# Final-block handling in the FFN stage's sync queue: storing the end-token context rows and ordering the last context load behind them

A Trainium2 kernel in raw Bass, reviewed for correctness before it was run.

## The reference

~~~python
import numpy as np
import jax
import jax.numpy as jnp
def _softmax(x, axis=-1):
    return jax.nn.softmax(x, axis=axis)
def _gelu(x):
    return jax.nn.gelu(x, approximate=True)
def _silu(x):
    return jax.nn.silu(x)
def _sigmoid(x):
    return jax.nn.sigmoid(x)
def _layernorm(x, axis=-1, eps=1e-05):
    m = jnp.mean(x, axis=axis, keepdims=True)
    v = jnp.var(x, axis=axis, keepdims=True)
    return (x - m) / jnp.sqrt(v + eps)
def _scatter_add(tgt, idx, src, axis=0):
    return tgt.at[idx].add(src)
def _segment_sum(src, seg, n):
    return jax.ops.segment_sum(src, seg, n)
kernel_name = 'mk_vit_tower_cls_d1_tok_img4096_r4_869221'
def setup_inputs(seed: int=0):
    np.random.seed(seed)
    _w = jnp.asarray
    def _rec_inputs():
        import jax
        import jax.numpy as jnp
        _rk = jax.random.key(seed)
        x = -0.00348982 + 0.707501 * jax.random.normal(jax.random.fold_in(_rk, 1), (32, 128, 64, 2), jnp.float32)
        cls_tok = 0.02 * jax.random.normal(jax.random.fold_in(_rk, 5), (1, 1, 1024), jnp.float32)
        return (x, cls_tok)
    x, cls_tok = _rec_inputs()
    def _L0_tok_setup():
        import jax, jax.numpy as jnp
        import numpy as np
        H, N, S, CH, LEN = (128, 64, 128, 1, 1024)
        def _s4d_kernel(log_dt, C, B, inv_A_real, A_imag, L):
            dt = jnp.exp(log_dt)
            Cc = C[..., 0] + 1j * C[..., 1]
            Bc = B[..., 0] + 1j * B[..., 1]
            A = -jnp.exp(inv_A_real) + 1j * A_imag
            rep = H // A.shape[0]
            A = jnp.tile(A, (rep, 1))
            Bc = jnp.tile(Bc, (rep, 1))
            dtA = A * dt[:, None]
            Cc = Bc[None, :, :] * Cc
            Cc = Cc * (jnp.exp(dtA) - 1.0) / A
            ell = jnp.arange(L, dtype=jnp.float32)
            V = jnp.exp(dtA[:, :, None] * ell)
            K = 2.0 * jnp.einsum('chn,hnl->chl', Cc, V).real
            return K.astype(jnp.float32)
        key = jax.random.key(seed)
        k1, k2 = jax.random.split(key, 2)
        log_dt = jax.random.uniform(k1, (H,), minval=float(np.log(0.001)), maxval=float(np.log(0.1))).astype(jnp.float32)
        inv_A_real = jnp.full((S, N), float(np.log(0.5)), dtype=jnp.float32)
        A_imag = jnp.tile((np.pi * jnp.arange(N, dtype=jnp.float32))[None, :], (S, 1))
        B = jnp.stack([jnp.ones((S, N), jnp.float32), jnp.zeros((S, N), jnp.float32)], axis=-1)
        C = (jax.random.normal(k2, (CH, H, N, 2)) * 0.5 ** 0.5).astype(jnp.float32)
        return {'log_dt': log_dt, 'C': C, 'B': B, 'inv_A_real': inv_A_real, 'A_imag': A_imag, 'L': LEN}
    _L0_tok_all = _L0_tok_setup()
    _L0_tok_in = {k: v for k, v in _L0_tok_all.items() if k in ('log_dt', 'B', 'inv_A_real', 'A_imag')}
    del _L0_tok_all
    def _L0_attn_setup():
        import math
        import jax, jax.numpy as jnp
        import numpy as np
        B, T, E = (2, 512, 1024)
        H, HKV = (32, 8)
        DH = E // H
        G = H // HKV
        ROPE_THETA = 500000.0
        ROPE_FACTOR = 32.0
        HI_FREQ_FACTOR = 4.0
        LO_FREQ_FACTOR = 1.0
        ORIG_CTX = 2048
        def _rope_cos_sin(t_len):
            inv_freq = 1.0 / ROPE_THETA ** (jnp.arange(0, DH, 2, dtype=jnp.float32) / DH)
            wavelen = 2.0 * math.pi / inv_freq
            cut_lo = ORIG_CTX / HI_FREQ_FACTOR
            cut_hi = ORIG_CTX / LO_FREQ_FACTOR
            inv_freq = jnp.where(wavelen > cut_hi, inv_freq / ROPE_FACTOR, inv_freq)
            smooth = (ORIG_CTX / wavelen - LO_FREQ_FACTOR) / (HI_FREQ_FACTOR - LO_FREQ_FACTOR)
            smoothed = (1.0 - smooth) * inv_freq / ROPE_FACTOR + smooth * inv_freq
            is_medium = ~(wavelen < cut_hi) & ~(wavelen > cut_lo)
            inv_freq = jnp.where(is_medium, smoothed, inv_freq)
            pos = jnp.arange(t_len, dtype=jnp.float32)
            freqs = pos[:, None] * inv_freq[None, :]
            emb = jnp.concatenate([freqs, freqs], axis=-1)
            return (jnp.cos(emb), jnp.sin(emb))
        def _rotate_half(x):
            x1, x2 = jnp.split(x, 2, axis=-1)
            return jnp.concatenate([-x2, x1], axis=-1)
        key = jax.random.key(seed)
        kx, kq, kk, kv, ko = jax.random.split(key, 5)
        w = lambda k, shape: jax.random.normal(k, shape, jnp.float32) * 0.02
        return {'x': jax.random.normal(kx, (B, T, E), jnp.float32), 'Wq': w(kq, (E, E)), 'Wk': w(kk, (HKV * DH, E)), 'Wv': w(kv, (HKV * DH, E)), 'Wo': w(ko, (E, E))}
    _L0_attn_all = _L0_attn_setup()
    _L0_attn_in = {k: v for k, v in _L0_attn_all.items() if k in ('Wq', 'Wk', 'Wv', 'Wo')}
    del _L0_attn_all
    def _L0_ffn_setup():
        import jax, jax.numpy as jnp
        import numpy as np
        N_BITS = 8
        QMAX = float(2 ** (N_BITS - 1) - 1)
        QMIN = -QMAX - 1.0
        EPS = 1e-08
        def _fq(x, scale):
            return jnp.clip(jnp.round(x / scale), QMIN, QMAX) * scale
        def fake_quant_per_token(x):
            max_abs = jnp.max(jnp.abs(x), axis=-1, keepdims=True)
            scale = jnp.maximum(max_abs / QMAX, EPS)
            return _fq(x, scale)
        def fake_quant_per_channel(w):
            max_abs = jnp.max(jnp.abs(w), axis=1, keepdims=True)
            scale = jnp.maximum(max_abs / QMAX, EPS)
            return _fq(w, scale)
        key = jax.random.key(seed)
        kx, kw, kb = jax.random.split(key, 3)
        B, S, D_IN, D_OUT = (4, 512, 1024, 1024)
        x = jax.random.normal(kx, (B, S, D_IN), dtype=jnp.float32)
        w = jax.random.normal(kw, (D_OUT, D_IN), dtype=jnp.float32) * 0.02
        b = jax.random.normal(kb, (D_OUT,), dtype=jnp.float32) * 0.02
        return {'x': x, 'w': w, 'b': b}
    _L0_ffn_all = _L0_ffn_setup()
    _L0_ffn_in = {k: v for k, v in _L0_ffn_all.items() if k in ('w', 'b')}
    del _L0_ffn_all
    return {'x': x, 'cls_tok': cls_tok, 'L0_tok_log_dt': _L0_tok_in['log_dt'], 'L0_tok_B': _L0_tok_in['B'], 'L0_tok_inv_A_real': _L0_tok_in['inv_A_real'], 'L0_tok_A_imag': _L0_tok_in['A_imag'], 'L0_attn_Wq': _L0_attn_in['Wq'], 'L0_attn_Wk': _L0_attn_in['Wk'], 'L0_attn_Wv': _L0_attn_in['Wv'], 'L0_attn_Wo': _L0_attn_in['Wo'], 'L0_ffn_w': _L0_ffn_in['w'], 'L0_ffn_b': _L0_ffn_in['b']}
def reference(x, cls_tok, L0_tok_log_dt, L0_tok_B, L0_tok_inv_A_real, L0_tok_A_imag, L0_attn_Wq, L0_attn_Wk, L0_attn_Wv, L0_attn_Wo, L0_ffn_w, L0_ffn_b):
    import jax
    import jax.numpy as jnp
    def _L0_tok_ref(log_dt, C, B, inv_A_real, A_imag, L):
        import jax, jax.numpy as jnp
        import numpy as np
        H, N, S, CH, LEN = (128, 64, 128, 1, 1024)
        def _s4d_kernel(log_dt, C, B, inv_A_real, A_imag, L):
            dt = jnp.exp(log_dt)
            Cc = C[..., 0] + 1j * C[..., 1]
            Bc = B[..., 0] + 1j * B[..., 1]
            A = -jnp.exp(inv_A_real) + 1j * A_imag
            rep = H // A.shape[0]
            A = jnp.tile(A, (rep, 1))
            Bc = jnp.tile(Bc, (rep, 1))
            dtA = A * dt[:, None]
            Cc = Bc[None, :, :] * Cc
            Cc = Cc * (jnp.exp(dtA) - 1.0) / A
            ell = jnp.arange(L, dtype=jnp.float32)
            V = jnp.exp(dtA[:, :, None] * ell)
            K = 2.0 * jnp.einsum('chn,hnl->chl', Cc, V).real
            return K.astype(jnp.float32)
        return _s4d_kernel(log_dt, C, B, inv_A_real, A_imag, L)
    def _L0_attn_ref(x, Wq, Wk, Wv, Wo):
        import math
        import jax, jax.numpy as jnp
        import numpy as np
        B, T, E = (2, 512, 1024)
        H, HKV = (32, 8)
        DH = E // H
        G = H // HKV
        ROPE_THETA = 500000.0
        ROPE_FACTOR = 32.0
        HI_FREQ_FACTOR = 4.0
        LO_FREQ_FACTOR = 1.0
        ORIG_CTX = 2048
        def _rope_cos_sin(t_len):
            inv_freq = 1.0 / ROPE_THETA ** (jnp.arange(0, DH, 2, dtype=jnp.float32) / DH)
            wavelen = 2.0 * math.pi / inv_freq
            cut_lo = ORIG_CTX / HI_FREQ_FACTOR
            cut_hi = ORIG_CTX / LO_FREQ_FACTOR
            inv_freq = jnp.where(wavelen > cut_hi, inv_freq / ROPE_FACTOR, inv_freq)
            smooth = (ORIG_CTX / wavelen - LO_FREQ_FACTOR) / (HI_FREQ_FACTOR - LO_FREQ_FACTOR)
            smoothed = (1.0 - smooth) * inv_freq / ROPE_FACTOR + smooth * inv_freq
            is_medium = ~(wavelen < cut_hi) & ~(wavelen > cut_lo)
            inv_freq = jnp.where(is_medium, smoothed, inv_freq)
            pos = jnp.arange(t_len, dtype=jnp.float32)
            freqs = pos[:, None] * inv_freq[None, :]
            emb = jnp.concatenate([freqs, freqs], axis=-1)
            return (jnp.cos(emb), jnp.sin(emb))
        def _rotate_half(x):
            x1, x2 = jnp.split(x, 2, axis=-1)
            return jnp.concatenate([-x2, x1], axis=-1)
        b, t, _ = x.shape
        q = (x @ Wq.T).reshape(b, t, H, DH).transpose(0, 2, 1, 3)
        k = (x @ Wk.T).reshape(b, t, HKV, DH).transpose(0, 2, 1, 3)
        v = (x @ Wv.T).reshape(b, t, HKV, DH).transpose(0, 2, 1, 3)
        cos, sin = _rope_cos_sin(t)
        cos = cos.astype(x.dtype)[None, None]
        sin = sin.astype(x.dtype)[None, None]
        q = q * cos + _rotate_half(q) * sin
        k = k * cos + _rotate_half(k) * sin
        qg = q.reshape(b, HKV, G, t, DH)
        scores = jnp.einsum('bhgtd,bhkd->bhgtk', qg.astype(jnp.float32), k.astype(jnp.float32)) / math.sqrt(DH)
        causal = jnp.tril(jnp.ones((t, t), dtype=bool))
        scores = jnp.where(causal[None, None, None], scores, jnp.finfo(jnp.float32).min)
        attn = jax.nn.softmax(scores, axis=-1).astype(x.dtype)
        ctx = jnp.einsum('bhgtk,bhkd->bhgtd', attn, v)
        out = ctx.reshape(b, H, t, DH).transpose(0, 2, 1, 3).reshape(b, t, E)
        return out @ Wo.T
    def _L0_ffn_ref(x, w, b):
        import jax, jax.numpy as jnp
        import numpy as np
        N_BITS = 8
        QMAX = float(2 ** (N_BITS - 1) - 1)
        QMIN = -QMAX - 1.0
        EPS = 1e-08
        def _fq(x, scale):
            return jnp.clip(jnp.round(x / scale), QMIN, QMAX) * scale
        def fake_quant_per_token(x):
            max_abs = jnp.max(jnp.abs(x), axis=-1, keepdims=True)
            scale = jnp.maximum(max_abs / QMAX, EPS)
            return _fq(x, scale)
        def fake_quant_per_channel(w):
            max_abs = jnp.max(jnp.abs(w), axis=1, keepdims=True)
            scale = jnp.maximum(max_abs / QMAX, EPS)
            return _fq(w, scale)
        w_q = fake_quant_per_channel(w)
        x_q = fake_quant_per_token(x)
        y = jnp.einsum('bsi,oi->bso', x_q, w_q) + b
        return y
    h = _L0_tok_ref(L0_tok_log_dt, x, L0_tok_B, L0_tok_inv_A_real, L0_tok_A_imag, 1024)
    h = jnp.concatenate([jnp.broadcast_to(cls_tok, (h.shape[0], 1, h.shape[2])), h], axis=1)
    h = h + _L0_attn_ref(_layernorm(h, axis=-1), L0_attn_Wq, L0_attn_Wk, L0_attn_Wv, L0_attn_Wo)
    h = h + _L0_ffn_ref(_layernorm(h, axis=-1), L0_ffn_w, L0_ffn_b)
    return h
_drawn_inputs = setup_inputs
def setup_inputs(seed=0):
    import zlib
    import numpy as np
    out = dict(_drawn_inputs(seed))
    spreads = {'L0_tok_inv_A_real': (-0.6931471824645996, 0.2)}
    factors = {}
    for name, (base, spread) in spreads.items():
        noise = np.random.default_rng([zlib.crc32(name.encode()), seed]).standard_normal(out[name].shape)
        drawn = base * np.exp(spread * noise) if base else spread * noise
        out[name] = jnp.asarray(drawn.astype(out[name].dtype))
    for name, factor in factors.items():
        out[name] = (out[name] * factor).astype(out[name].dtype)
    return out
~~~

## The kernel before

This version passed the check below.

Parts that the change does not touch are left out, as marked.

~~~python
from contextlib import ExitStack
from dataclasses import dataclass
import math
from typing import Any
import numpy as np
import concourse.bass as bass
from concourse import mybir
F32 = mybir.dt.float32
F32R = mybir.dt.float32r
BF16 = mybir.dt.bfloat16
I32 = mybir.dt.int32
ALU = mybir.AluOpType
ACT = mybir.ActivationFunctionType
AX = mybir.AxisListType
P = 128
NB = 32
NH = 128
NS = 64
L = 1024
JB = 8
PB = L // JB
HEADS, HKV, DH = 32, 8, 32
GQ = HEADS // HKV
HALVES = HEADS // 16
EC = L // P
KV = HKV * DH
QKV = L + 2 * KV
NBLK = QKV // 512
BK = 512
MAGIC = 12582912.0
TWO_PI_DOWN = 6.2831845
PI_DOWN = 3.1415925
NEG = -1.0e30
CP, CH = 16, 8
NCP = NH // CP
SLOTS = 2 * JB + 2
C_ID, C_MASK = 0, P
C_CQ = C_MASK + P
C_SQ, C_CK, C_SK = C_CQ + DH, C_CQ + 2 * DH, C_CQ + 3 * DH
C_EK = C_CQ + 4 * DH
C_KEEP = C_EK + 2 * DH
C_IOTA, C_SWAP, C_QT = 0, PB, PB + P
C_MIX = PB + P + 8
C_ALL = C_KEEP + C_MIX
# ... lines 45 to 81 left out
def exists(tile, count):
    return not fixed(tile) or 0 <= number(tile) < count
def has_rows(tile):
    return not fixed(tile) or -1 <= number(tile) < NB
def last_rows(tile):
    return at(tile, -1)
# ... lines 88 to 93 left out
ARENA = 52080
W_BLOCK = 2 * EC * BK
MIX = (
# ... lines 97 to 110 left out
MIX_LOOP = (("yb", 8192, (2, CP, PB), F32), ("ho", 44096, (2, CH, 2 * PB), F32), ("cls_sb", 48192, (L,), F32))
WEIGHTS = tuple((f"w_{part}{b}", W_BLOCK * b + EC * BK * i, (EC, BK), F32R)
                for b in range(NBLK) for i, part in enumerate(("hi", "lo")))
RAW = (("raw2", 31808, (4, L), F32), ("raw1", 35904, (4, L), F32), ("raw0", 40000, (4, L), F32))
W_PREP = (("w_raw", 36928, (4, L), F32), ("wq", 50496, (2, L), BF16))
ATTENTION = (
# ... lines 117 to 124 left out
WO_RAW = (("wo_raw", 0, (EC, L), F32),)
FFN = (
# ... lines 127 to 135 left out
def overlaid(nc, ctx, *layouts):
    tensors = {}
    for i, layout in enumerate(layouts):
        with ExitStack() as placed:
            end = 0
            for name, first, shape, dtype in layout:
                assert first >= end and first % 8 == 0, name
                if first > end:
                    placed.enter_context(nc.sbuf_tensor(f"gap{i}_{end}", [P, first - end], F32))
                tensors[name] = placed.enter_context(nc.sbuf_tensor(name, [P] + list(shape), dtype))
                end = first + -(-columns(shape, dtype) // 8) * 8
                assert end <= ARENA, name
    ctx.enter_context(nc.sbuf_tensor("arena", [P, ARENA], F32))
    return tensors
def overlaid_banks(nc, ctx, *layouts):
    tensors = {}
    for layout in layouts:
        with ExitStack() as placed:
            for name, shape, dtype in layout:
                tensors[name] = placed.enter_context(nc.psum_tensor(name, [P] + list(shape), dtype))
    ctx.enter_context(nc.psum_tensor("banks", [P, 8, BK], F32))
# ... lines 157 to 177 left out
def mix_stage(nc, ctx, x, log_dt, B, inv_A, A_im, consts, h_dram, sbuf, psum, cst, ident_b, half_c, less_magic,
              rows_stored, products, rows_out, powers_ready, load_next):
    OUT_BANKS = 4
    S_DECAY, S_TURN = 2 * JB, 2 * JB + 1
    def sem(name):
        return ctx.enter_context(nc.semaphore("mix_" + name))
# ... lines 184 to 221 left out
    XR = NB // 4
    PAIRS = CH // 2
    R_SMALL = 3
    WARM_TURNS = 6
    G_TURNS = 2 * JB // 4
    TURNS = [("x", i) for i in range(R_SMALL)] + [("small", 0)] + [("x", i) for i in range(R_SMALL, XR)] + \
            [("swap", i) for i in range(OUT_BANKS)] + [("g", i) for i in range(G_TURNS)] + \
            [("swap", i) for i in range(OUT_BANKS, XR)]
    COPIED = [turn for turn in TURNS if turn[0] != "g"]
# ... lines 231 to 421 left out
    def vector(v):
# ... lines 423 to 427 left out
        V = nc.vector
# ... lines 429 to 543 left out
def attention_stage(nc, ctx, cls, h_dram, p_dram, ctx_dram, tail_dram, ml_dram, v0_dram, scale_dram, sbuf, psum, small_sb, cst,
                    ident_b, half_c, less_magic, h_stored, products, rows_out, powers_ready, raw_in, load_w, shared):
    XROUNDS = EC * P // BK
    STEPS = HKV
    WHOLE = P + 1
    TAIL = (-1, 1)
    def sem(name):
        return ctx.enter_context(nc.semaphore("att_" + name))
# ... lines 552 to 563 left out
    S_BANK = ps[0:4]
    C_BANK = ps[4]
    Y_BANK = ps[5]
    PROJ = [ps[6], ps[7]]
# ... lines 568 to 578 left out
    ROUNDS = [("w", i) for i in range(EC)] + [("x", i) for i in range(XROUNDS)] + \
             [("w", i) for i in range(EC, NBLK * EC)]
    R_MIX, R_ALL = EC, len(ROUNDS)
# ... lines 582 to 623 left out
    ml_stored = shared["ml_stored"]
    rest_out = shared["rest_out"]
    def group_at(t, s, lag):
        return (shifted(t, -1), s - lag) if s >= lag else (shifted(t, -2), s - lag + STEPS)
# ... lines 628 to 673 left out
    def load(eng, t):
        if not at(t, 0):
            eng.wait_ge(xn_ready, XROUNDS * (nth(t) - 1))
        eng.dma_start(hbuf[:, t[1], :], h_dram[bass.ds(number(t), 1)].rearrange("a t e -> (a t) e")
                      ).then_inc(h_loaded[t[1]], 16)
    def sync(sp, load_scales):
# ... lines 680 to 715 left out
        def body(t):
# ... lines 717 to 719 left out
            if at(t, -2):
                load_w_pair(0)
                load_w_pair(1)
                sp.dma_start(h_dram[NB, NB:P], cls.rearrange("a b e -> (a b) e").to_broadcast([P - NB, L])
                             ).then_inc(rest_out, 16)
                sp.dma_start(h_dram[NB, 0:NB], h_dram[0:NB, P - 1, :]).then_inc(rest_out, 16)
            if at(t, 0):
                turn_w(0)
# ... lines 728 to 762 left out
    def gpsimd(pool):
        G = nc.gpsimd
# ... lines 765 to 804 left out
        def body(t):
# ... lines 806 to 813 left out
            for s in range(STEPS):
                if s == 2 and exists(b, NB):
                    pool.wait_ge(v_stored, nth(b) + 1)
                    if not fixed(b) or number(b) >= 2:
                        pool.wait_ge(weighed, 2 * (number(b) - 1))
                        pool.wait_ge(v0_out, 16)
                if s == 3 and has_rows(n) and not last_rows(n):
                    pool.wait_ge(rstd_ready, nth(n) + 1)
                    pool.wait_ge(x_turned, 2 * nth(n))
                d, g = group_at(t, s, 3)
                if exists(d, NB):
                    normalise_p(d, g)
                if s == 1 and has_rows(b) and not last_rows(b):
                    rope_sum(b, 2)
                if s == 2 and has_rows(n):
                    inverse_deviation(n)
                if s == 2 and exists(b, NB):
                    move_v(b)
                if s == 3 and has_rows(n) and not last_rows(n):
                    normalise(n, 0)
                if s == 4 and has_rows(t):
# ... lines 835 to 839 left out
                if s == 4 and exists(b, NB):
                    save_q(b, 1)
                if s == 5 and has_rows(n) and not last_rows(n):
                    normalise(n, 1)
                if s == 7 and has_rows(t):
# ... lines 845 to 869 left out
    def tensor(pe, turn_wo, project_first):
        PARTS = ((xT_hi, w_hi), (xT_hi, w_lo), (xT_lo, w_hi))
        def project(t, n0, n1):
            for n in range(n0, n1):
# ... lines 874 to 877 left out
                if r == 0:
                    if not (at(t, 0) and blk == 0):
                        at_least(pe, rot_ready, q - 1)
                    if blk == 2:
# ... lines 882 to 894 left out
                x_part, w_part = PARTS[part]
                tok = 0 if blk == 0 and not last_rows(t) else 1
                mm = nc.tensor.matmul(bank[:], x_part[:, t[1], e, tok:tok + P], w_part[blk][:, e, :],
                                      start=(r == 0), stop=(r == EC * 3 - 1))
# ... lines 899 to 999 left out
    def scalar(act, copy_wo, split_first, load_wo, load_first):
# ... lines 1001 to 1042 left out
        def body(t):
            b, c, n = shifted(t, -1), shifted(t, -2), shifted(t, 1)
            for s in range(STEPS):
                if wo_rounds_at(t, s):
                    copy_wo(act, wo_rounds_at(t, s)[0])
                    copy_wo(act, wo_rounds_at(t, s)[1])
                if s == 0 and exists(shifted(t, 2), NB) and not (fixed(t) and number(t) <= 0):
                    load(act, shifted(t, 2))
                if s == 0 and exists(b, NB):
# ... lines 1052 to 1082 left out
    def vector(v, lower_wo, split_first):
        V = nc.vector
# ... lines 1085 to 1143 left out
            V.tensor_tensor(b[:, :, hd:DH], bank[:, :, 0:hd],
                            cst[rows, sin + hd:sin + DH].unsqueeze(1).to_broadcast([count, heads, hd]),
                            ALU.mult).then_inc(rot_ready, NBLK if last_rows(t) else 1)
        def part_turned(b, g):
            n = STEPS * number(b) + g
            v.wait_ge(p_ready, n + 1)
            at_least(v, p_parted[g % 2], 256 * number(b) + 64 * (g // 2))
            if at(b, 0) and g == 0:
                for i in range(2):
                    v.wait_ge(w_turned[i], 8 * EC)
            V.transpose(pB[:, g % 2].rearrange("p k h f -> p h k f"),
                        pr[:, g % 4].rearrange("p h (k f) -> p h k f", k=4)).then_inc(p_turned, 1)
        def mask(b, g):
            n = STEPS * number(b) + g
            v.wait_ge(scored, 2 * number(b) + g // 4 + 1)
            at_least(v, exp_done, n - 1)
            V.tensor_tensor(sm[:, g % 2], S_BANK[g % 4][:].rearrange("p (q k) -> p q k", q=GQ),
                            cst[:, C_MASK:C_MASK + P].unsqueeze(1).to_broadcast([P, GQ, P]),
                            ALU.add).then_inc(masked, 1)
        def row_maximum(b, g):
            n = STEPS * number(b) + g
            if g == 0 and (not fixed(b) or number(b) >= 2):
                v.wait_ge(ml_stored[b[1]], 16 * b[0])
            v.wait_ge(masked, n + 1)
            V.tensor_reduce(ml[:, b[1], 0, heads_of(g)], sm[:, g % 2], AX.X, ALU.max, negate=True
                            ).then_inc(negmax_ready, 1)
        def inverse(b, g):
            n = STEPS * number(b) + g
            v.wait_ge(exp_done, n + 1)
            at_least(v, p_ready, n - 1)
            V.reciprocal(ri[:, g % 2, :], ml[:, b[1], 1, heads_of(g)]).then_inc(inverse_ready, 1)
        def round_w(i):
            both = slice(2 * i, 2 * i + 2)
            v.wait_ge(w_in[i % 2], 16 * (i // 2 + 1))
            V.tensor_reduce(wmax[:, both], w_raw[:, 2 * (i % 2):2 * (i % 2) + 2, :], AX.X, ALU.max,
                            apply_absolute_value=True).then_inc(wmax_ready, 1)
            v.wait_ge(wmax_ready, i + 1)
            V.tensor_scalar(wsc[:, both], wmax[:, both], 1.0 / 127.0, 1e-8, ALU.mult, ALU.max).then_inc(w_scaled, 1)
            v.wait_ge(w_scaled, i + 1)
            V.reciprocal(winv[:, both], wsc[:, both]).then_inc(winv_ready, 1)
            v.wait_ge(winv_ready, i + 1)
            for u in (2 * i, 2 * i + 1):
                V.tensor_scalar(w_raw[:, u % 4, :], w_raw[:, u % 4, :], winv[:, u:u + 1], MAGIC, ALU.mult, ALU.add
                                ).then_inc(w_rounded, 1)
        def body(t):
            b, n = shifted(t, -1), shifted(t, 1)
            for s in range(STEPS):
                d, g = group_at(t, s, 3)
                if exists(d, NB):
                    inverse(d, g)
                d, g = group_at(t, s, 4)
                if exists(d, NB):
                    part_turned(d, g)
                if s == 7 and has_rows(n):
                    split_x(n, 0)
                d, g = group_at(t, s, 1)
                if exists(d, NB):
                    mask(d, g)
                    row_maximum(d, g)
                if s == 0 and has_rows(b) and not last_rows(b):
                    rotate(b, 2)
                if s == 0 and (last_rows(n) or at(n, 0)):
                    statistics(n)
                for r in rounds_at(t, s):
                    lower_round(r)
                if s == 1 and has_rows(n) and not last_rows(n) and not at(n, 0):
                    statistics(n)
                if s == 3 and has_rows(t):
                    rotate(t, 0)
                if s == 4 and last_rows(n):
                    normalise_last_rows(n)
                if s == 6 and has_rows(t) and not last_rows(t):
                    rotate(t, 1)
                if s == 7 and has_rows(n):
                    split_x(n, 1)
                i = w_round_at(t, s)
                if i is not None:
                    round_w(i)
                if s == 0 and at(t, NB):
                    split_first(v)
                if wo_rounds_at(t, s):
                    lower_wo(v, wo_rounds_at(t, s)[0])
                    lower_wo(v, wo_rounds_at(t, s)[1])
        def cls_statistics():
            v.wait_ge(cls_in, 16)
            for q in range(2):
                V.bn_stats(st[:, q, :], cls_sb[:, q * BK:(q + 1) * BK]).then_inc(cls_stats, 1)
            v.wait_ge(cls_stats, 2)
            V.bn_aggr(mv[:], st[:].rearrange("p a b -> p (a b)")).then_inc(cls_stats, 1)
            v.wait_ge(cls_stats, 3)
            V.tensor_scalar(ve[:], mv[:, 1:2], 1e-5, None, ALU.add).then_inc(cls_var_ready, 1)
        v.wait_ge(powers_ready, NCP)
        cls_statistics()
        for r in range(R_MIX):
            if r == 2:
                v.wait_ge(cls_rstd_ready, 1)
                V.tensor_scalar(xn[:], cls_sb[:], mv[:, 0:1], rstd[:], ALU.subtract, ALU.mult
                                ).then_inc(cls_xn_ready, 1)
            lower_round(r)
        iterations(v, body)
    def turn_first(pe, i):
        pe_round(pe, 2 * i)
        pe_round(pe, 2 * i + 1)
    def copy_first(act, i):
        act_round(act, 2 * i)
        act_round(act, 2 * i + 1)
    return Engines(sync, gpsimd, tensor, scalar, vector), turn_first, copy_first, load_cls, load_last_rows, x_turned, \
        scored, rope_ready, xn_ready
def ffn_stage(nc, ctx, bias, h_dram, ctx_dram, tail_dram, v0_dram, scale_dram, ml_dram, out, sbuf, psum, cst, ident_b, half_c,
              small_sb, wo_in, shared, x_turned, scored, rope_ready, xn_ready):
    NT = NB + 1
    WO_ROUNDS = 2 * EC
    PER_HALF = 3 * EC
    TURN_COUNT = 16
    def sem(name):
        return ctx.enter_context(nc.semaphore("ffn_" + name))
    wo_raw, wo_hi, wo_lo, wq8 = sbuf["wo_raw"], sbuf["wo_hi"], sbuf["wo_lo"], sbuf["wq8"]
    w_scale, bias_sb, ctx_in = sbuf["w_scale"], sbuf["bias_sb"], sbuf["ctx_in"]
    h_in = [sbuf["h_in0"], sbuf["h_in1"]]
    cT_hi, cT_lo, h1, hb, xn, xr = sbuf["cT_hi"], sbuf["cT_lo"], sbuf["h1"], sbuf["hb"], sbuf["f_xn"], sbuf["xr"]
    ya, yo, xq, xqT = sbuf["ya"], sbuf["yo"], sbuf["xq"], sbuf["xqT"]
    prod, ctx_end, c_end = sbuf["prod"], sbuf["ctx_end"], sbuf["c_end"]
    q_end, k_end, v_end = sbuf["q_end"], sbuf["k_end"], sbuf["v_end"]
    ml_end, s_end, nm_end, e_end, w_end = sbuf["ml_end"], sbuf["s_end"], sbuf["nm_end"], sbuf["e_end"], sbuf["w_end"]
    st, mv, ve, rstd, gate, xm, xs, xi = small_sb
    ident = cst[:, C_ID:C_ID + P]
    C_BANK = [psum["ffn_c0"], psum["ffn_c1"]]
    Y_BANK = [psum["ffn_y0"], psum["ffn_y1"]]
    O_BANK = [psum["ffn_o0"], psum["ffn_o1"]]
    wo_turned = sem("wo_turned")
    wo_hi_done = sem("wo_hi_done")
    wo_lo_done = sem("wo_lo_done")
    scales_in = sem("scales_in")
    bias_in = sem("bias_in")
    ctx_loaded = [sem(f"ctx_loaded{i}") for i in range(2)]
    h_loaded = [sem(f"h_loaded{i}") for i in range(2)]
    ml_in = sem("ml_in")
    c_turned = sem("c_turned")
    c_hi = sem("c_hi")
    c_lo = sem("c_lo")
    out_proj = sem("out_proj")
    resid = sem("resid")
    stats = sem("stats")
    aggr = sem("aggr")
    var_ready = sem("var_ready")
    rstd_ready = sem("rstd_ready")
    normed = sem("normed")
    max_ready = sem("max_ready")
    scale_ready = sem("scale_ready")
    inverse_ready = sem("inverse_ready")
    rounded = sem("rounded")
    xq_ready = sem("xq_ready")
    xq_turned = [sem(f"xq_turned{i}") for i in range(2)]
    dense = sem("dense")
    scaled = sem("scaled")
    biased = sem("biased")
    out_ready = sem("out_ready")
    last_ready = sem("last_ready")
    out_stored = [sem(f"out_stored{i}") for i in range(2)]
    c_end_turned = sem("c_end_turned")
    q_end_turned = sem("q_end_turned")
    end_link = sem("end_link")
    end_args = sem("end_args")
    end_exp = sem("end_exp")
    end_ready = sem("end_ready")
    weighed, masked, p_parted, p_turned = shared["weighed"], shared["masked"], shared["p_parted"], shared["p_turned"]
    ctx_ready = shared["ctx_ready"]
    ctx_stored, ctx_saved, ml_stored = shared["ctx_stored"], shared["ctx_saved"], shared["ml_stored"]
    q_saved = shared["q_saved"]
    rest_out, scales_out, v_stored = shared["rest_out"], shared["scales_out"], shared["v_stored"]
    v0_out = shared["v0_out"]
    def last_rows(t):
        return at(t, NB)
    def turned_ctx(n, r):
        return C_BANK[r][:] if last_rows(n) else ctx_in[:, n[1], r * BK:(r + 1) * BK]
    def iterations(eng, body):
        body((0, 0))
        body((0, 1))
        body((1, 0))
        body((1, 1))
        with eng.Fori(2, NB // 2 - 1) as m:
            body((m, 0))
            body((m, 1))
        for m in range(NB // 2 - 1, NB // 2 + 1):
            body((m, 0))
            body((m, 1))
        body((NB // 2 + 1, 0))
    def load_ctx(sp, n):
        if not fixed(n) or number(n) >= 2:
            sp.wait_ge(c_lo, 2 * number(n) - 2)
        if not last_rows(n):
            for half in range(2):
                sp.wait_ge(ctx_stored[half], 16 * (number(n) + 1))
        src = tail_dram if last_rows(n) else ctx_dram[bass.ds(number(n), 1)].rearrange("a t e -> (a t) e")
        sp.dma_start(ctx_in[:, n[1], :], src).then_inc(ctx_loaded[n[1]], 16)
    def load_h(sp, n):
        if not fixed(n) or number(n) >= 2:
            sp.wait_ge(resid, 2 * number(n) - 2)
        sp.dma_start(h_in[n[1]][:], h_dram[bass.ds(number(n), 1)].rearrange("a t e -> (a t) e")
                     ).then_inc(h_loaded[n[1]], 16)
    def load_first(sp):
        sp.wait_ge(xn_ready, 2 * (NB + 1))
        sp.wait_ge(x_turned, 2 * NB + 2)
        load_ctx(sp, (0, 0))
        load_h(sp, (0, 0))
        load_ctx(sp, (0, 1))
    def load_scales(sp):
        sp.wait_ge(rope_ready, NBLK * (NB + 1))
        sp.wait_ge(scales_out, 16)
        sp.dma_start(w_scale[:], scale_dram.to_broadcast([P, L])).then_inc(scales_in, 16)
        sp.wait_ge(scored, 2 * NB)
        sp.dma_start(bias_sb[:], bias.rearrange("(a o) -> a o", a=1).to_broadcast([P, L])).then_inc(bias_in, 16)
    def sync(sp):
        def store(c):
            if last_rows(c):
                sp.wait_ge(last_ready, 1)
                for p in range(2):
                    sp.wait_ge(out_stored[p], 16 * NB // 2)
                sp.dma_start(out[:, P, :], yo[0:NB, c[1], :]).then_inc(out_stored[c[1]], 16)
                sp.dma_start(out[:, 0, :], yo[NB:2 * NB, c[1], :]).then_inc(out_stored[c[1]], 16)
            else:
                sp.wait_ge(out_ready, number(c) + 1)
                sp.dma_start(out[bass.ds(number(c), 1), 1:P + 1, :].rearrange("a t e -> (a t) e"),
                             yo[:, c[1], :]).then_inc(out_stored[c[1]], 16)
        def turn_xq(c):
            sp.dma_start(xqT[:, c[1]], xq[:, c[1], :], transpose=True).then_inc(xq_turned[c[1]], 16)
        def body(t):
            if exists(shifted(t, 2), NT):
                load_ctx(sp, shifted(t, 2))
            c = shifted(t, -1)
            if exists(c, NT):
                sp.wait_ge(xq_ready, number(c) + 1)
                if not fixed(c) or number(c) >= 2:
                    sp.wait_ge(dense, 2 * number(c) - 2)
            if exists(shifted(t, 1), NT) and not at(t, 0):
                load_h(sp, shifted(t, 1))
            if exists(c, NT):
                turn_xq(c)
            if exists(shifted(t, -2), NT):
                store(shifted(t, -2))
            if at(t, 2):
                sp.wait_ge(v0_out, 16)
                for q in range(GQ):
                    sp.dma_start(tail_dram[NB:P].rearrange("t (g q d) -> t g q d", g=HKV, q=GQ)[:, :, q, :],
                                 v0_dram.rearrange("o (g d) -> o g d", g=HKV).to_broadcast([P - NB, HKV, DH])
                                 ).then_inc(rest_out, 16)
            if at(t, 3):
                sp.wait_ge(end_ready, 1)
                sp.dma_start(tail_dram[0:NB], ctx_end[0:NB]).then_inc(rest_out, 16)
                sp.wait_ge(rest_out, 16 * (3 + GQ))
        for i in range(2):
            sp.wait_ge(p_parted[i], 256 * NB)
        load_h(sp, (0, 1))
        for i in range(2):
            sp.wait_ge(ml_stored[i], 16 * NB // 2)
        sp.dma_start(ml_end[0:NB].rearrange("p s h -> p (s h)"), ml_dram).then_inc(ml_in, 16)
        iterations(sp, body)
        for p in range(2):
            sp.wait_ge(out_stored[p], 16 * ((NT + 1 - p) // 2 + (p == NB % 2)))
    def gpsimd(pool):
        def body(t):
            u = number(t)
            if exists(t, NT):
                pool.wait_ge(var_ready, u + 1)
                nc.gpsimd.tensor_tensor(rstd[:], ve[:], half_c[:], ALU.pow).then_inc(rstd_ready, 1)
                if not fixed(t) or u >= 2:
                    pool.wait_ge(out_ready, u - 1)
                if at(t, 0):
                    pool.wait_ge(bias_in, 16)
                for half in range(2):
                    cols = slice(half * BK, (half + 1) * BK)
                    if half == 0:
                        pool.wait_ge(normed, u + 1)
                    else:
                        pool.wait_ge(xq_ready, u + 1)
                    done = nc.gpsimd.tensor_tensor(hb[:, t[1], cols], h1[:, t[1], cols], bias_sb[:, cols], ALU.add)
                done.then_inc(biased, 1)
            c = shifted(t, -1)
            if exists(c, NT) and not last_rows(c):
                pool.wait_ge(biased, number(c) + 1)
                pool.wait_ge(scaled, 2 * number(c) + 2)
                at_least(pool, out_stored[c[1]], 16 * c[0])
                nc.gpsimd.tensor_tensor(yo[:, c[1], :], ya[:, c[1], :], hb[:, c[1], :], ALU.add).then_inc(out_ready, 1)
        pool.wait_ge(weighed, 2 * NB)
        iterations(pool, body)
    PARTS = ((cT_hi, wo_hi), (cT_hi, wo_lo), (cT_lo, wo_hi))
    def project(pe, t, n0, n1):
        u = number(t)
        for n in range(n0, n1):
            half, r = divmod(n, PER_HALF)
            e, part = divmod(r, 3)
            if n == 0:
                pe.wait_ge(c_hi, 2 * u + 2)
                pe.wait_ge(c_lo, 2 * u + 2)
            if r == 0:
                at_least(pe, resid, 2 * u + half - 1)
            c_part, w_part = PARTS[part]
            mm = nc.tensor.matmul(O_BANK[half][:], c_part[:, t[1], e, :], w_part[:, e, half * BK:(half + 1) * BK],
                                  start=(r == 0), stop=(r == PER_HALF - 1))
            if r == PER_HALF - 1:
                mm.then_inc(out_proj, 1)
    def turn_wo(pe, r):
        b, f = divmod(r, EC)
        if f == 0:
            pe.wait_ge(wo_in[b], 16)
        if r >= 2:
            pe.wait_ge(wo_hi_done, r - 1)
            pe.wait_ge(wo_lo_done, r - 1)
        for q in range(4):
            mm = nc.tensor.transpose(O_BANK[r % 2][:, q * P:(q + 1) * P],
                                     wo_raw[:, 4 * b + q, f * P:(f + 1) * P], ident)
        mm.then_inc(wo_turned, 1)
    def project_first(pe, s):
        if s == 1:
            pe.wait_ge(wo_hi_done, WO_ROUNDS)
            pe.wait_ge(wo_lo_done, WO_ROUNDS)
        per_step = -(-2 * PER_HALF // 7)
        project(pe, (0, 0), (s - 1) * per_step, min(s * per_step, 2 * PER_HALF))
    def copy_wo(act, r):
        b, f = divmod(r, EC)
        act.wait_ge(wo_turned, r + 1)
        nc.scalar.copy(wo_hi[:, f, b * BK:(b + 1) * BK], O_BANK[r % 2][:]).then_inc(wo_hi_done, 1)
    def lower_wo(v, r):
        b, f = divmod(r, EC)
        v.wait_ge(wo_hi_done, r + 1)
        nc.vector.tensor_tensor(wo_lo[:, f, b * BK:(b + 1) * BK], O_BANK[r % 2][:],
                                wo_hi[:, f, b * BK:(b + 1) * BK].bitcast(F32), ALU.subtract).then_inc(wo_lo_done, 1)
    def upper_ctx(act, n):
        if not fixed(n) or number(n) >= 2:
            act.wait_ge(out_proj, 2 * number(n) - 2)
        if not last_rows(n):
            act.wait_ge(ctx_loaded[n[1]], 16 * (n[0] + 1))
        for r in range(2):
            if last_rows(n):
                act.wait_ge(c_turned, r + 1)
            nc.scalar.copy(cT_hi[:, n[1], 4 * r:4 * r + 4, :].rearrange("p c k -> p (c k)"),
                           turned_ctx(n, r)).then_inc(c_hi, 1)
    def lower_ctx(v, n, r):
        v.wait_ge(c_hi, 2 * number(n) + r + 1)
        nc.vector.tensor_tensor(cT_lo[:, n[1], 4 * r:4 * r + 4, :].rearrange("p c k -> p (c k)"), turned_ctx(n, r),
                                cT_hi[:, n[1], 4 * r:4 * r + 4, :].rearrange("p c k -> p (c k)").bitcast(F32),
                                ALU.subtract).then_inc(c_lo, 1)
    def upper_first(act):
        upper_ctx(act, (0, 0))
    def lower_first(v):
        for r in range(2):
            lower_ctx(v, (0, 0), r)
    def tensor(pe):
        def turn_last_rows(n, r):
            pe.wait_ge(ctx_loaded[n[1]], 16 * (n[0] + 1))
            for q in range(4):
                mm = nc.tensor.transpose(C_BANK[r][:, q * P:(q + 1) * P],
                                         ctx_in[:, n[1], (4 * r + q) * P:(4 * r + q + 1) * P], ident)
            mm.then_inc(c_turned, 1)
        def turn_q_end():
            pe.wait_ge(q_saved, 2 * NB)
            for c in range(EC):
                mm = nc.tensor.transpose(C_BANK[c // 4][0:NB, (c % 4) * P:(c % 4 + 1) * P], q_end[:, c, :], ident)
            mm.then_inc(q_end_turned, 1)
        def turn_c_end():
            pe.wait_ge(ctx_saved, 2 * NB)
            pe.wait_ge(end_args, 1)
            for c in range(EC):
                mm = nc.tensor.transpose(C_BANK[c // 4][:, (c % 4) * P:(c % 4 + 1) * P], c_end[:, c, :], ident)
            mm.then_inc(c_end_turned, 1)
        def dense_layer(c, half):
            u = number(c)
            if half == 0:
                pe.wait_ge(xq_turned[c[1]], TURN_COUNT * (c[0] + 1))
            at_least(pe, scaled, 2 * u + half - 1)
            for e in range(EC):
                mm = nc.tensor.matmul(Y_BANK[half][:], xqT[:, c[1], e, :], wq8[:, e, half * BK:(half + 1) * BK],
                                      start=(e == 0), stop=(e == EC - 1))
            mm.then_inc(dense, 1)
        def body(t):
            c, n = shifted(t, -1), shifted(t, 1)
            if exists(t, NT) and not at(t, 0):
                project(pe, t, 0, 2 * PER_HALF)
            if last_rows(n):
                turn_last_rows(n, 0)
                turn_last_rows(n, 1)
            if exists(c, NT):
                dense_layer(c, 0)
                dense_layer(c, 1)
            if at(t, 0):
                turn_q_end()
            if at(t, 2):
                turn_c_end()
        pe.wait_ge(ctx_ready, 2 * NB)
        pe.wait_ge(masked, 8 * NB)
        for i in range(2):
            pe.wait_ge(shared["w_turned"][i], 8 * EC)
        iterations(pe, body)
    def scalar(act):
        def body(t):
            c, n = shifted(t, -1), shifted(t, 1)
            if exists(n, NT) and not last_rows(n):
                upper_ctx(act, n)
            if last_rows(n):
                upper_ctx(act, n)
            if at(t, 1):
                act.wait_ge(end_args, 1)
                nc.scalar.activation(e_end[0:NB], w_end[0:NB], ACT.Exp).then_inc(end_exp, 1)
        iterations(act, body)
    def vector(v):
        V = nc.vector
        def residual(t, half):
            u = number(t)
            cols = slice(half * BK, (half + 1) * BK)
            if half == 0:
                v.wait_ge(h_loaded[t[1]], 16 * (t[0] + 1))
                at_least(v, biased, u - 1)
            v.wait_ge(out_proj, 2 * u + half + 1)
            V.tensor_tensor(h1[:, t[1], cols], O_BANK[half][:], h_in[t[1]][:, cols], ALU.add).then_inc(resid, 1)
            v.wait_ge(resid, 2 * u + half + 1)
            V.bn_stats(st[:, half, :], h1[:, t[1], cols]).then_inc(stats, 1)
        def variance(t):
            u = number(t)
            v.wait_ge(stats, 2 * u + 2)
            V.memset(gate[:], 0.0)
            V.bn_aggr(mv[:], st[:].rearrange("p a b -> p (a b)")).then_inc(aggr, 1)
            v.wait_ge(aggr, u + 1)
            V.tensor_scalar(ve[:], mv[:, 1:2], 1e-5, None, ALU.add).then_inc(var_ready, 1)
        def quantise(t):
            u = number(t)
            v.wait_ge(rstd_ready, u + 1)
            V.tensor_scalar(xn[:], h1[:, t[1], :], mv[:, 0:1], rstd[:], ALU.subtract, ALU.mult).then_inc(normed, 1)
            v.wait_ge(normed, u + 1)
            V.tensor_reduce(xm[:], xn[:], AX.X, ALU.max, apply_absolute_value=True).then_inc(max_ready, 1)
            v.wait_ge(max_ready, u + 1)
            V.tensor_scalar(xs[:, t[1], :], xm[:], 1.0 / 127.0, 1e-8, ALU.mult, ALU.max).then_inc(scale_ready, 1)
            v.wait_ge(scale_ready, u + 1)
            V.reciprocal(xi[:], xs[:, t[1], :]).then_inc(inverse_ready, 1)
            v.wait_ge(inverse_ready, u + 1)
            V.tensor_scalar(xr[:], xn[:], xi[:], MAGIC, ALU.mult, ALU.add).then_inc(rounded, 1)
            v.wait_ge(rounded, u + 1)
            if at(t, 0):
                v.wait_ge(weighed, 2 * NB)
            if not fixed(t) or u >= 2:
                v.wait_ge(xq_turned[t[1]], TURN_COUNT * t[0])
            V.tensor_scalar(xq[:, t[1], :], xr[:], -MAGIC, None, ALU.add).then_inc(xq_ready, 1)
# ... lines 1585 to 1602 left out
        R = slice(0, NB)
# ... lines 1604 to 1647 left out
        def body(t):
            c, n = shifted(t, -1), shifted(t, 1)
            if exists(t, NT):
                residual(t, 0)
            if exists(n, NT) and not last_rows(n):
                lower_ctx(v, n, 0)
                lower_ctx(v, n, 1)
# ... lines 1655 to 1677 left out
def program(nc, x, cls_tok, log_dt, B, inv_A, A_im, Wq, Wk, Wv, Wo, w, bias, consts, out):
    h_dram = nc.dram_tensor("h_rows", (NB + 1, P, L), F32, kind="Internal").ap()
    ctx_dram = nc.dram_tensor("ctx_turned", (NB, P, L), F32, kind="Internal").ap()
    p_dram = nc.dram_tensor("p_blocks", (HKV, P, 4, P), F32, kind="Internal").ap()
    tail_dram = nc.dram_tensor("ctx_last_rows", (P, L), F32, kind="Internal").ap()
    ml_dram = nc.dram_tensor("softmax_last_rows", (NB, 2 * HEADS), F32, kind="Internal").ap()
    v0_dram = nc.dram_tensor("cls_value", (1, KV), F32, kind="Internal").ap()
    scale_dram = nc.dram_tensor("w_scales", (1, L), F32, kind="Internal").ap()
    with ExitStack() as ctx:
# ... lines 1687 to 1693 left out
        def sb(name, shape, dt=F32):
            return ctx.enter_context(nc.sbuf_tensor(name, [P] + list(shape), dt))
        def sem(name):
            return ctx.enter_context(nc.semaphore(name))
# ... lines 1698 to 1711 left out
        shared = {name: sem(name) for name in ("v_stored", "rope_ready", "masked", "p_turned", "weighed",
                                               "ctx_ready", "ctx_saved", "q_saved", "rest_out", "scales_out", "v0_out")}
        shared["ctx_stored"] = [sem(f"ctx_stored{i}") for i in range(2)]
        shared["w_turned"] = [sem(f"w_turned{i}") for i in range(2)]
# ... lines 1716 to 1766 left out
_INS = ['x', 'cls_tok', 'L0_tok_log_dt', 'L0_tok_B', 'L0_tok_inv_A_real', 'L0_tok_A_imag', 'L0_attn_Wq',
        'L0_attn_Wk', 'L0_attn_Wv', 'L0_attn_Wo', 'L0_ffn_w', 'L0_ffn_b']
def kernel(**inputs):
# ... lines 1770 to 1773 left out
    for name in _INS:
        a = np.ascontiguousarray(inputs[name])
        arrays[f"in_{name}_dram"] = a
        args.append(nc.dram_tensor(f"in_{name}_dram", a.shape, mybir.dt.from_np(a.dtype), kind="ExternalInput").ap())
    arrays["in_shape_constants_dram"] = shape_constants()
    args.append(nc.dram_tensor("in_shape_constants_dram", (P, C_ALL), F32, kind="ExternalInput").ap())
    args.append(nc.dram_tensor("out_0_dram", (NB, P + 1, L), F32, kind="ExternalOutput").ap())
# ... lines 1781 to 1783 left out
~~~

## The change

The SP queue should no longer stall early in the FFN stage for the write that assembles `tail_dram`. The store of `ctx_end` moves one iteration later. The wait for all pieces of the tail moves to `load_ctx`, just before the last block reads `tail_dram`. The DRAM round trip then overlaps the steady iterations, and the dependency is stated next to its consumer.

~~~diff
--- before.py
+++ after.py
@@ -1330,9 +1330,11 @@
         body((NB // 2 + 1, 0))
     def load_ctx(sp, n):
         if not fixed(n) or number(n) >= 2:
             sp.wait_ge(c_lo, 2 * number(n) - 2)
-        if not last_rows(n):
+        if last_rows(n):
+            sp.wait_ge(rest_out, 16 * (3 + GQ))
+        else:
             for half in range(2):
                 sp.wait_ge(ctx_stored[half], 16 * (number(n) + 1))
         src = tail_dram if last_rows(n) else ctx_dram[bass.ds(number(n), 1)].rearrange("a t e -> (a t) e")
         sp.dma_start(ctx_in[:, n[1], :], src).then_inc(ctx_loaded[n[1]], 16)
@@ -1386,12 +1388,11 @@
                 for q in range(GQ):
                     sp.dma_start(tail_dram[NB:P].rearrange("t (g q d) -> t g q d", g=HKV, q=GQ)[:, :, q, :],
                                  v0_dram.rearrange("o (g d) -> o g d", g=HKV).to_broadcast([P - NB, HKV, DH])
                                  ).then_inc(rest_out, 16)
-            if at(t, 3):
+            if at(t, 4):
                 sp.wait_ge(end_ready, 1)
                 sp.dma_start(tail_dram[0:NB], ctx_end[0:NB]).then_inc(rest_out, 16)
-                sp.wait_ge(rest_out, 16 * (3 + GQ))
         for i in range(2):
             sp.wait_ge(p_parted[i], 256 * NB)
         load_h(sp, (0, 1))
         for i in range(2):
~~~

## The check

The check is the build for the chip, then a run in the instruction-level simulator with its race detector on. The run must end, and the outputs must be finite and agree with the reference within bounds. The ways it can end:

A. it passes
B. a data race: two accesses to the same memory (SBUF, PSUM or DRAM) that nothing orders, a PSUM bank conflict among them
C. a semaphore race: a wait that different increments can meet, or an increment or clear that is not ordered with a wait and can change what the wait sees
D. deadlock or hang: instructions wait on each other for ever, whether the build finds the cycle, the simulator stops, or the run times out
E. NaN or inf turns up in an output or on the way
F. wrong values: finite, but they differ from the reference by more than the check allows
G. a read of memory that was never written or still holds another tile's data, or an access out of bounds
H. the build refuses the kernel: no space, an operand or instruction that the hardware rules do not allow, or a check of the builder such as low-precision accumulation
I. the chip stops the program with an error

## The review, before the run

**Buffers and ordering as designed.** `tail_dram` has two writers on SP. Four broadcast stores under `at(t, 2)` fill rows NB..P, and the `ctx_end` store fills rows 0..NB. Its one reader is `load_ctx` for n = NB, now behind `sp.wait_ge(rest_out, 16 * (3 + GQ))`. Waiting for the full total just before the read is the right form, provided every increment is issued.

**Count of `rest_out`.** With GQ = 4 the threshold is 16 × 7 = 112.
- The attention stage adds two increments of 16, for the `h_dram[NB, NB:P]` and `h_dram[NB, 0:NB]` stores.
- The FFN `at(t, 2)` block adds four.
- The `ctx_end` store adds one.

The total is exactly 112 only if the `ctx_end` store is emitted. Without it the semaphore ends at 96.

**Which iteration is t = 4?** FFN `iterations` calls `body` with fixed pairs (0,0), (0,1), (1,0), (1,1), which are t = 0..3. It then enters `with eng.Fori(2, NB // 2 - 1) as m`, so m runs 2..14 and covers t = 4..29 with a register for m. Fixed calls resume at (15,0), which is t = 30, and end at (17,0), which is t = 34.

So t = 4 is the first trip of the hardware loop, and no fixed pair has number 4. The body of `at` is not shown, but its uses fix its meaning. `last_rows(t)` is `at(t, NB)`, and `if at(t, 0): pool.wait_ge(bias_in, 16)` stands in a body that is also traced with register m. It must be a build-time test that is false for a tile that is not fixed, as the pattern `not fixed(t) or number(t) >= 2` also suggests.

Hence `if at(t, 4)` is false in every traced body. The wait on `end_ready` and the store `sp.dma_start(tail_dram[0:NB], ctx_end[0:NB])` disappear from the program. The old `at(t, 3)` was the last peeled iteration, (1,1).

**Consequence.** In the loop, `load_ctx(sp, shifted(t, 2))` has a register index, so it takes the `else` branch, which waits only for `ctx_stored`. At t = 30, `shifted(t, 2)` is the fixed tile 32 and `last_rows(n)` is true. SP waits for 112 while `rest_out` stays at 96, and nothing left in any stream shown raises it.

Being first in the body, this wait blocks `load_h` of 31, `turn_xq` of 29 and `store` of 28. PE then stops in `dense_layer` of (14,1): it wants `xq_turned[1]` ≥ 240 and finds 224. VectorE stops in `residual` of 31: it wants `h_loaded[1]` ≥ 256 and finds 240. The run cannot end.

**Could something else come first?**
- `tail_dram[0:NB]` is never written, but its read lies behind the wait that never passes, so no unwritten read or NaN is reached.
- `ctx_end` loses its only visible reader, which adds no race.
- `end_ready` is raised and not waited on, which is harmless.
- The `ctx_in` slot is safe: for n = 32 `c_lo` ≥ 62 covers block 30, the previous user of slot 0. That wait can pass, because `load_ctx` of 30 was issued at t = 28.
- The early `sp.wait_ge(rest_out, …)` at t = 3 guarded only the tail load, so removing it exposes no other visible consumer.
- The wait counts the sum of all stores, so no subset of increments can meet it early.
- Shapes, dtypes and numerics are unchanged.

**Least trusted place.** It is `if at(t, 4):` against the loop bounds in `iterations`. The remaining doubt is an eighth `rest_out` increment in the omitted lines. That is unlikely, because the literal `3 + GQ` matches the visible stores one for one and the old version waited for it right after the last of them.

Chances: A 3%, B 1%, C 1%, D 92%, E 0.5%, F 0.5%, G 1%, H 0.5%, I 0.5%.

Forecast: D

## The result

The version deadlocked.

~~~text
DeadlockException: Deadlock detected!
simulate(): machine quiescent with 7 timeline(s) still parked — deadlock:
  core 0 I-1758: parked on SemWait { wait: SyncWait { sync_type: semaphore, id: 227, ant_name: Some("ffn_scaled"), wait_mode: sem_ge_imm, wait_value: Some(60), wait_reg: None }, receive_overhead_ns: 8 }
  core 0 I-4920: parked on SemWait { wait: SyncWait { sync_type: semaphore, id: 225, ant_name: Some("ffn_xq_turned1"), wait_mode: sem_ge_imm, wait_value: Some(240), wait_reg: None }, receive_overhead_ns: 12 }
  core 0 I-6352: parked on SemWait { wait: SyncWait { sync_type: semaphore, id: 209, ant_name: Some("ffn_c_turned"), wait_mode: sem_ge_imm, wait_value: Some(1), wait_reg: None }, receive_overhead_ns: 8 }
  core 0 I-6354: parked on DeviceAcquire { device: Engine { engine: Activation, component: WAIT_STAGE }, role: OTHER, parts: DeviceParts { mask: 65535, mode: 0 } }
  core 0 I-8188: parked on SemWait { wait: SyncWait { sync_type: semaphore, id: 226, ant_name: Some("ffn_dense"), wait_mode: sem_ge_imm, wait_value: Some(59), wait_reg: None }, receive_overhead_ns: 11 }
  core 0 I-8282: parked on DeviceAcquire { device: Engine { engine: Activation, component: WAIT_STAGE }, role: OTHER, parts: DeviceParts { mask: 65535, mode: 0 } }
  core 0 I-961: parked on SemWait { wait: SyncWait { sync_type: semaphore, id: 118, ant_name: Some("rest_out"), wait_mode: sem_ge_imm, wait_value: Some(112), wait_reg: None }, receive_overhead_ns: 0 }
  The program has branches, so an instruction said to be still to come may never run.
  Core 0: SP is stuck at I-961 (DMACopy, kernel.py:1340): rest_out (Sem118) is 96 and must be >= 112. Everything found on this core that adds to it has run; SP I-850 (DMACopy, kernel.py:1389) is the last in program order.
  Core 0: PL is stuck at I-1758 (EventSemaphore, just before kernel.py:1427): ffn_scaled (Sem227) is 58 and must be >= 60. DVE I-8189 (TensorScalarPtr, kernel.py:1593) would add 1, but comes 1 instruction after I-8188, where DVE is stuck; 7 more instructions would add to it.
  Core 0: DVE is stuck at I-8188 (EventSemaphore, just before kernel.py:1593): ffn_dense (Sem226) is 58 and must be >= 59. PE I-4928 (Matmult, kernel.py:1516) would add 1, but comes 8 instructions after I-4920, where PE is stuck; 7 more instructions would add to it.
  Core 0: ACT is stuck at I-6352 (TensorCopy, kernel.py:1480): ffn_c_turned (Sem209) is 0 and must be >= 1. PE I-4994 (Matmult, kernel.py:1496) would add 1, but comes 69 instructions after I-4920, where PE is stuck; 1 more instruction would add to it.
[cut]
~~~

## The repair

A later version passed the same check. Against the failing version:

~~~diff
--- before.py
+++ after.py
@@ -1364,18 +1364,21 @@
                 sp.dma_start(out[:, P, :], yo[0:NB, c[1], :]).then_inc(out_stored[c[1]], 16)
                 sp.dma_start(out[:, 0, :], yo[NB:2 * NB, c[1], :]).then_inc(out_stored[c[1]], 16)
             else:
                 sp.wait_ge(out_ready, number(c) + 1)
                 sp.dma_start(out[bass.ds(number(c), 1), 1:P + 1, :].rearrange("a t e -> (a t) e"),
                              yo[:, c[1], :]).then_inc(out_stored[c[1]], 16)
         def turn_xq(c):
             sp.dma_start(xqT[:, c[1]], xq[:, c[1], :], transpose=True).then_inc(xq_turned[c[1]], 16)
         def body(t):
+            if at(t, NB - 2):
+                sp.wait_ge(end_ready, 1)
+                sp.dma_start(tail_dram[0:NB], ctx_end[0:NB]).then_inc(rest_out, 16)
             if exists(shifted(t, 2), NT):
                 load_ctx(sp, shifted(t, 2))
             c = shifted(t, -1)
             if exists(c, NT):
                 sp.wait_ge(xq_ready, number(c) + 1)
                 if not fixed(c) or number(c) >= 2:
                     sp.wait_ge(dense, 2 * number(c) - 2)
             if exists(shifted(t, 1), NT) and not at(t, 0):
                 load_h(sp, shifted(t, 1))
@@ -1383,21 +1386,18 @@
                 turn_xq(c)
             if exists(shifted(t, -2), NT):
                 store(shifted(t, -2))
             if at(t, 2):
                 sp.wait_ge(v0_out, 16)
                 for q in range(GQ):
                     sp.dma_start(tail_dram[NB:P].rearrange("t (g q d) -> t g q d", g=HKV, q=GQ)[:, :, q, :],
                                  v0_dram.rearrange("o (g d) -> o g d", g=HKV).to_broadcast([P - NB, HKV, DH])
                                  ).then_inc(rest_out, 16)
-            if at(t, 4):
-                sp.wait_ge(end_ready, 1)
-                sp.dma_start(tail_dram[0:NB], ctx_end[0:NB]).then_inc(rest_out, 16)
         for i in range(2):
             sp.wait_ge(p_parted[i], 256 * NB)
         load_h(sp, (0, 1))
         for i in range(2):
             sp.wait_ge(ml_stored[i], 16 * NB // 2)
         sp.dma_start(ml_end[0:NB].rearrange("p s h -> p (s h)"), ml_dram).then_inc(ml_in, 16)
         iterations(sp, body)
         for p in range(2):
             sp.wait_ge(out_stored[p], 16 * ((NT + 1 - p) // 2 + (p == NB % 2)))
~~~

## Which parts matter

Each of these was run through the same check:

- only the part of the repair at lines 1373 to 1373 (from `if exists(shifted(t, 2), NT):`) of the failing version: passed the check
- only the part of the repair at lines 1392 to 1394 (from `if at(t, 4):`) of the failing version: deadlocked, as before

## Why

**The fault.** The store of the end-token context rows moved from the guard `if at(t, 3):` to `if at(t, 4):`, and no traced body ever meets the new guard.

FFN `iterations` calls `body` with the fixed pairs (0,0), (0,1), (1,0), (1,1), which are t = 0 to 3. It then enters `with eng.Fori(2, NB // 2 - 1) as m`. With NB = 32, m runs from 2 to 14, so t = 4 to 29 carry a register. Fixed pairs resume at (15,0), which is t = 30, and end at t = 34. The number 4 exists only as the first trip of the hardware loop. The body of `at` is left out, but the tool message agrees that it is false there.

**The arithmetic.** The new wait in `load_ctx` asks for `16 * (3 + GQ)` = 112. The attention stage adds 2 × 16 to `rest_out` with its two `h_dram[NB, ...]` stores. The block under `at(t, 2)` adds 4 × 16. That makes 96, and the missing `ctx_end` store would have been the seventh increment.

The tool reads the same: `rest_out` "is 96 and must be >= 112", and everything found that adds to it has run. The last adder is SP I-850 at kernel.py:1389, the broadcast store. No adder from line 1394 exists.

**The order.** `last_rows(n)` first holds in `load_ctx` at SP's fixed t = 30, for n = 32. SP I-850 stands before I-961 in SP's stream and has run, and nothing after it raises the semaphore. SP therefore parks at I-961, with `load_h` of 31, `turn_xq` of 29 and `store` of 28 still behind it. The others follow:
- PE I-4920 wants `ffn_xq_turned1` ≥ 240, that is 16 × 15 for tile (14,1) = 29. Its adder is SP's `turn_xq`, behind I-961.
- DVE I-8188 wants `ffn_dense` ≥ 59. PE I-4928, which comes 8 instructions after I-4920, would supply it.
- Pool I-1758 wants `ffn_scaled` ≥ 60. DVE has 58 and is stuck one instruction before the next increment.
- ACT I-6352 wants `ffn_c_turned` ≥ 1. PE I-4994, 69 instructions after I-4920, would be an adder.

So this is one wait that can never be met, with the other engines stopped behind it, and not a cycle among engines.

**The repair.** The added block `if at(t, NB - 2):` waits for `end_ready` and stores `ctx_end`. NB - 2 = 30 is a fixed pair, so the store is emitted and the total becomes 112. It stands above `load_ctx` in the same body, so SP issues the store before it waits for it.

The run with only this part passed. It is a cure: the rows are written again, and the tail load still waits for all seven stores.

Removing `if at(t, 4):` and its two lines is only clean-up. That part alone deadlocked as before, as expected of a block that emits nothing.

Deleting the new wait instead would let the load read `tail_dram[0:NB]`, which nothing shown writes (not run). Placing the new block below `load_ctx` at t = 30 would make SP wait for its own later store (not run).

**Not settled.** The two `DeviceAcquire` entries are not tied to a line by the text shown, and the message is cut. The lines that raise `end_ready` are left out, though the repaired run shows that it is reached in time. Whether the late store gains or loses time is not measured.

## On a chip

Yes: the chip would hang too, because the increment is missing from the instruction stream and SP would wait for 112 with 96 for ever. The Trainium skill's page "Debugging Trainium Hangs" lists an unsatisfiable set of semaphore waits among the causes of kernel hangs and describes such a run ending in an execution timeout. No run on a chip is shown.

## The review in hindsight

The review named the cause and the letter. The deciding step was to write out which t values are fixed: "t = 4 is the first trip of the hardware loop, and no fixed pair has number 4". The count of `rest_out`, 96 against 112, is exactly what the tool printed. The stop in SP's t = 30 body and PE's wait for 240 also came out as forecast.

One side claim was wrong and another too broad. The review said "VectorE stops in `residual` of 31: it wants `h_loaded[1]` ≥ 256 and finds 240". The tool shows DVE parked on `ffn_dense` ≥ 59, which depends on PE. Much of VectorE's body is left out, so the order of that work against `residual` could not be read from the text, and the claim should have been marked as a guess. The review did not list where Pool and ACT would stop. The review also said that the early wait "guarded only the tail load". In the code shown the two `h_dram[NB, ...]` stores count on `rest_out` too, and `load_h` of 32 reads those rows. That load comes at t = 31, behind the new wait in `load_ctx` at t = 30, so no consumer was exposed. None of these points affects the cause.

## What to carry to other kernels

When a block is guarded by a build-time test on the iteration number, list which iterations are traced with fixed numbers and which lie in the hardware loop before moving the guard. Where the test is false for a register, as here, a guard that names a loop trip drops its block without an error at build. Then add up the increments that are actually emitted and compare them with every wait on that semaphore. Check as well that an increment issued by the waiting engine's own stream stands before the wait.
